# A change to a kernel

A Trainium2 kernel in Tile for eight cores. Each change is traced through the code before it is run; then its result is given, and at the end why.

## The reference

~~~python
import numpy as np
import jax
import jax.numpy as jnp
def _softmax(x, axis=-1):
    return jax.nn.softmax(x, axis=axis)
def _gelu(x):
    return jax.nn.gelu(x, approximate=True)
def _silu(x):
    return jax.nn.silu(x)
def _sigmoid(x):
    return jax.nn.sigmoid(x)
def _layernorm(x, axis=-1, eps=1e-05):
    m = jnp.mean(x, axis=axis, keepdims=True)
    v = jnp.var(x, axis=axis, keepdims=True)
    return (x - m) / jnp.sqrt(v + eps)
def _scatter_add(tgt, idx, src, axis=0):
    return tgt.at[idx].add(src)
def _segment_sum(src, seg, n):
    return jax.ops.segment_sum(src, seg, n)
kernel_name = 'mk_flamingo_gated_d1_seqx_r4_629428'
def setup_float32(seed: int=0):
    np.random.seed(seed)
    _w = jnp.asarray
    def _rec_inputs():
        import jax
        import jax.numpy as jnp
        _rk = jax.random.key(0)
        x = -0.0002928 + 1 * jax.random.normal(jax.random.fold_in(_rk, 1), (32, 256, 256), jnp.float32)
        _lenS = 256 - jax.random.randint(jax.random.fold_in(_rk, 7), (32,), 0, max(1, 256 // 4) + 1, jnp.int32)
        _lenS2 = 77 - jax.random.randint(jax.random.fold_in(_rk, 8), (32,), 0, max(1, 77 // 4) + 1, jnp.int32)
        _ctx_2048P = jax.random.normal(jax.random.fold_in(_rk, 11), (32, 16, 512), jnp.float32)
        _ctx_2048c = jax.random.dirichlet(jax.random.fold_in(_rk, 511), 0.3 * jnp.ones((16,), jnp.float32), (32, 77))
        _ctx_2048t = jnp.einsum('bsk,bkd->bsd', _ctx_2048c, _ctx_2048P)
        _ctx_2048t = _ctx_2048t * jax.lax.rsqrt(jnp.mean(jnp.square(_ctx_2048t)) + 1e-12) * 0.953939
        ctx_2048 = -0.000514642 + 1.00011 * (_ctx_2048t + 0.3 * jax.random.normal(jax.random.fold_in(_rk, 611), (32, 77, 512), jnp.float32))
        _g = jax.random.normal(jax.random.fold_in(_rk, 9001), (2, 1), jnp.float32)
        _g = jnp.sign(_g) * jnp.maximum(jnp.abs(_g), 1.0) + (_g == 0) * 1.0
        g_xattn = _g[0]
        g_ffn = _g[1]
        return (x, ctx_2048, g_xattn, g_ffn)
    x, ctx_2048, g_xattn, g_ffn = _rec_inputs()
    def _L0_xattn_setup():
        import jax, jax.numpy as jnp
        import numpy as np
        NUM_HEADS = 16
        key = jax.random.key(0)
        ks = jax.random.split(key, 5)
        dim = 256
        B, N, N_c = (4, 256, 64)
        x = jax.random.normal(ks[0], (B, N, dim), dtype=jnp.float32)
        context = jax.random.normal(ks[1], (B, N_c, 2 * dim), dtype=jnp.float32)
        w_qkv = jax.random.normal(ks[2], (3 * dim, dim), dtype=jnp.float32) * 0.02
        w_proj = jax.random.normal(ks[3], (dim, dim), dtype=jnp.float32) * 0.02
        b_proj = jax.random.normal(ks[4], (dim,), dtype=jnp.float32) * 0.02
        return {'x': x, 'context': context, 'w_qkv': w_qkv, 'w_proj': w_proj, 'b_proj': b_proj}
    _L0_xattn_all = _L0_xattn_setup()
    _L0_xattn_in = {k: v for k, v in _L0_xattn_all.items() if k in ('w_qkv', 'w_proj', 'b_proj')}
    del _L0_xattn_all
    def _L0_ffn_setup():
        import jax, jax.numpy as jnp
        import numpy as np
        NUM_EXPERTS = 8
        TOP_K = 2
        CAPACITY_FACTOR = 1.25
        key = jax.random.key(0)
        k1, k2, k3, k4, k5 = jax.random.split(key, 5)
        B, S, H, I, E = (4, 512, 256, 1024, NUM_EXPERTS)
        return {'hidden_states': jax.random.normal(k1, (B, S, H), dtype=jnp.float32), 'router_gate': jax.random.normal(k2, (H, E), dtype=jnp.float32) * 0.02, 'gate_w': jax.random.normal(k3, (E, H, I), dtype=jnp.float32) * 0.02, 'up_w': jax.random.normal(k4, (E, H, I), dtype=jnp.float32) * 0.02, 'down_w': jax.random.normal(k5, (E, I, H), dtype=jnp.float32) * 0.02}
    _L0_ffn_all = _L0_ffn_setup()
    _L0_ffn_in = {k: v for k, v in _L0_ffn_all.items() if k in ('router_gate', 'gate_w', 'up_w', 'down_w')}
    del _L0_ffn_all
    return {'x': x, 'ctx_2048': ctx_2048, 'g_xattn': g_xattn, 'g_ffn': g_ffn, 'L0_xattn_w_qkv': _L0_xattn_in['w_qkv'], 'L0_xattn_w_proj': _L0_xattn_in['w_proj'], 'L0_xattn_b_proj': _L0_xattn_in['b_proj'], 'L0_ffn_router_gate': _L0_ffn_in['router_gate'], 'L0_ffn_gate_w': _L0_ffn_in['gate_w'], 'L0_ffn_up_w': _L0_ffn_in['up_w'], 'L0_ffn_down_w': _L0_ffn_in['down_w']}
def reference_float32(x, ctx_2048, g_xattn, g_ffn, L0_xattn_w_qkv, L0_xattn_w_proj, L0_xattn_b_proj, L0_ffn_router_gate, L0_ffn_gate_w, L0_ffn_up_w, L0_ffn_down_w):
    import jax
    import jax.numpy as jnp
    def _L0_xattn_ref(x, context, w_qkv, w_proj, b_proj):
        import jax, jax.numpy as jnp
        import numpy as np
        NUM_HEADS = 16
        B, N, C = x.shape
        H = NUM_HEADS
        D = C // H
        scale = D ** (-0.5)
        qkv = (x @ w_qkv.T).reshape(B, N, 3, H, D).transpose(2, 0, 3, 1, 4)
        q, k, v = (qkv[0], qkv[1], qkv[2])
        N_c = context.shape[1]
        kv = context.reshape(B, N_c, 2, H, D).transpose(2, 0, 3, 1, 4)
        extra_k, extra_v = (kv[0], kv[1])
        k = jnp.concatenate([extra_k, k], axis=2)
        v = jnp.concatenate([extra_v, v], axis=2)
        dtype = q.dtype
        attn = jnp.einsum('bhnd,bhmd->bhnm', q * scale, k).astype(jnp.float32)
        attn = jax.nn.softmax(attn, axis=-1).astype(dtype)
        out = jnp.einsum('bhnm,bhmd->bhnd', attn, v)
        out = out.transpose(0, 2, 1, 3).reshape(B, N, C)
        return out @ w_proj.T + b_proj
    def _L0_ffn_ref(hidden_states, router_gate, gate_w, up_w, down_w):
        import jax, jax.numpy as jnp
        import numpy as np
        NUM_EXPERTS = 8
        TOP_K = 2
        CAPACITY_FACTOR = 1.25
        B, S, H = hidden_states.shape
        E = router_gate.shape[1]
        K = TOP_K
        x = hidden_states.reshape(-1, H)
        T = x.shape[0]
        cap = int(CAPACITY_FACTOR * ((T * K + E - 1) // E))
        probs = jax.nn.softmax(x @ router_gate, axis=-1)
        topw, topi = jax.lax.top_k(probs, K)
        topw = topw / (topw.sum(-1, keepdims=True) + 1e-09)
        gates = jnp.zeros((T, E), x.dtype).at[jnp.arange(T)[:, None], topi].set(topw)
        top_g, tok_idx = jax.lax.top_k(gates.T, cap)
        xe = x[tok_idx]
        h = jax.nn.silu(jnp.einsum('ech,ehi->eci', xe, gate_w)) * jnp.einsum('ech,ehi->eci', xe, up_w)
        ye = jnp.einsum('eci,eih->ech', h, down_w) * top_g[..., None]
        out = jnp.zeros_like(x).at[tok_idx.reshape(-1)].add(ye.reshape(-1, H))
        return out.reshape(B, S, H)
    x = x + jnp.tanh(g_xattn[0]) * _L0_xattn_ref(_layernorm(x, axis=-1), ctx_2048, L0_xattn_w_qkv, L0_xattn_w_proj, L0_xattn_b_proj)
    x = x + jnp.tanh(g_ffn[0]) * _L0_ffn_ref(_layernorm(x, axis=-1), L0_ffn_router_gate, L0_ffn_gate_w, L0_ffn_up_w, L0_ffn_down_w)
    return x
_drawn_inputs = setup_float32
def setup_float32(seed=0):
    import zlib
    import numpy as np
    out = dict(_drawn_inputs(seed))
    spreads = {}
    factors = {'L0_xattn_w_qkv': 8.0,
     'L0_xattn_b_proj': 3.784,
     'L0_ffn_router_gate': 8.693,
     'ctx_2048': 8.0,
     'L0_ffn_gate_w': 2.671}
    for name, (base, spread) in spreads.items():
        noise = np.random.default_rng([zlib.crc32(name.encode()), seed]).standard_normal(out[name].shape)
        drawn = base * np.exp(spread * noise) if base else spread * noise
        out[name] = jnp.asarray(drawn.astype(out[name].dtype))
    for name, factor in factors.items():
        out[name] = (out[name] * factor).astype(out[name].dtype)
    return out
def setup_inputs():
    return {k: jnp.asarray(v).astype(jnp.bfloat16) for k, v in setup_float32(0).items()}
def reference(**inputs):
    out = reference_float32(**{k: v.astype(jnp.float32) for k, v in inputs.items()})
    return jax.tree.map(lambda v: v.astype(jnp.bfloat16), out)
~~~

## The kernel

This version passes the check below. Parts that the changes do not touch are left out, as marked.

~~~python
import concourse.bass as bass
import concourse.tile as tile
from concourse import mybir
BF = mybir.dt.bfloat16
F32 = mybir.dt.float32
I32 = mybir.dt.int32
U32 = mybir.dt.uint32
AF = mybir.ActivationFunctionType
ALU = mybir.AluOpType
AX = mybir.AxisListType
ALL = [list(range(8))]
MESH = ("core_a", "core_b", "hbm")
NB, NQ, NCX, NH = 4, 256, 77, 16
# ... lines 14 to 19 stand in the diff
    nc = tc.nc
    x, ctx = ins["x"], ins["ctx_2048"]
    wqkv, wproj, bproj = ins["L0_xattn_w_qkv"], ins["L0_xattn_w_proj"], ins["L0_xattn_b_proj"]
    rgate, gw, uw, dw = ins["L0_ffn_router_gate"], ins["L0_ffn_gate_w"], ins["L0_ffn_up_w"], ins["L0_ffn_down_w"]
    out = outs[0]
    xd = [nc.dram_tensor(f"xd{h}", [8 * 512, ROW], I32) for h in range(2)]
    y2 = [nc.dram_tensor(f"y2{h}", [1024, 256], BF) for h in range(2)]
    from contextlib import ExitStack
    es = ExitStack()
    cs = es.enter_context(tc.tile_pool(name="cs", bufs=1))
    wk = es.enter_context(tc.tile_pool(name="wk", bufs=2))
    psm = es.enter_context(tc.tile_pool(name="psm", bufs=1, space=bass.MemoryType.PSUM))
    prs = ExitStack()
    ats = ExitStack()
    at = ats.enter_context(tc.tile_pool(name="at", bufs=1))
    aw = ats.enter_context(tc.tile_pool(name="aw", bufs=2))
# ... lines 36 to 42 stand in the diff
        turn[kind] += 1
        return tiles[turn[kind] % len(tiles)]
    def bigt():
        return take("big", bigs)
    def bank(kind, shape, dt):
        t = take(kind, kinds[kind])[:]
        if dt != F32:
            t = t.bitcast(dt)
        n = 1
        for d in shape[1:]:
            n *= d
        t = t[:, 0:n]
        if len(shape) == 3:
            t = t.rearrange("p (a b) -> p a b", a=shape[1])
        return t
    def misc(shape, dt):
        return bank("misc", shape, dt)
    def sco(shape, dt):
        return bank("sco", shape, dt)
    xb = cs.tile([128, 8, 256], BF, name="xb")
    wqn = pr.tile([128, 6, 256], BF, name="wqn")
    wpn = pr.tile([128, 2, 256], BF, name="wpn")
    cx = pr.tile([128, NB, 512], BF, name="cx")
    gb = cs.tile([1, 2], BF, name="gb")
    bp = cs.tile([1, 256], BF, name="bp")
    rg = cs.tile([128, 2, 8], BF, name="rg")
    nc.sync.dma_start(out=xb[:, 0:2], in_=x[0:1].rearrange("b (q p) c -> p (b q) c", p=128))
    nc.scalar.dma_start(out=gb[:, 0:1], in_=ins["g_xattn"][:].unsqueeze(0))
    nc.scalar.dma_start(out=gb[:, 1:2], in_=ins["g_ffn"][:].unsqueeze(0))
    nc.sync.dma_start(out=wqn[:], in_=wqkv[:, :].rearrange("(m p) c -> p m c", p=128))
    nc.sync.dma_start(out=xb[:, 2:8], in_=x[1:4].rearrange("b (q p) c -> p (b q) c", p=128))
    nc.sync.dma_start(out=cx[0:NCX], in_=ctx[:, :, :].rearrange("b s d -> s b d"))
    nc.scalar.dma_start(out=bp[:], in_=bproj[:].unsqueeze(0))
    nc.sync.dma_start(out=wpn[:], in_=wproj[:, :].rearrange("(m p) c -> p m c", p=128))
    nc.scalar.dma_start(out=rg[:], in_=rgate[:, :].rearrange("(k p) e -> p k e", p=128))
    gt = cs.tile([1, 2], F32, name="gt")
    nc.scalar.activation(gt[:], gb[:], AF.Tanh)
    NE = 6
    def load_expert(pool, e):
        g = pool.tile([128, 2, 1024], BF, name=f"wg{e}")
        u = pool.tile([128, 2, 1024], BF, name=f"wu{e}")
        d = pool.tile([128, 8, 256], BF, name=f"wd{e}")
        nc.sync.dma_start(out=g[:], in_=gw[e].rearrange("(k p) i -> p k i", p=128))
        nc.sync.dma_start(out=u[:], in_=uw[e].rearrange("(k p) i -> p k i", p=128))
        nc.sync.dma_start(out=d[:], in_=dw[e].rearrange("(k p) c -> p k c", p=128))
        return g, u, d
    ident = cs.tile([128, 128], BF, name="ident")
    upper = cs.tile([128, 128], BF, name="upper")
    ones = cs.tile([128, 128], BF, name="ones")
    mhalf = cs.tile([128, 8], F32, name="mhalf")
    onef = cs.tile([1, 128], F32, name="onef")
    wqT = pr.tile([128, 2, 4, 4, 32], BF, name="wqT")
    wkT = pr.tile([128, 2, 4, 4, 32], BF, name="wkT")
    nc.vector.memset(wqT[:], 0.0)
    nc.vector.memset(wkT[:], 0.0)
    nc.vector.memset(onef[:], 1.0)
    nc.gpsimd.memset(ones[:], 1.0)
    nc.gpsimd.affine_select(out=ident[:], in_=ones[:], compare_op=ALU.is_equal, fill=0.0, base=0, pattern=[[-1, 128]], channel_multiplier=1)
    nc.gpsimd.memset(mhalf[:], -0.5)
    cp = pr.tile([128, NB, 16, 32], BF, name="cp")
    nc.gpsimd.memset(cp[:], 0.0)
    for g in range(4):
        nc.gpsimd.memset(cp[:, :, 4 * g:4 * g + 4, 16 + g:17 + g], 1.0)
    V = [at.tile([128, 3, 16, 17], BF, name=f"V{b}") for b in range(NB)]
    for b in range(NB):
        nc.gpsimd.memset(V[b][:, :, :, 16:17], 1.0)
    NMP = 3
    mpad = [at.tile([128, 4, 32], BF, name=f"mpad{i}") for i in range(NMP)]
    for i in range(NMP):
        nc.gpsimd.memset(mpad[i][:], 0.0)
    oc = cs.tile([128, 4, 1], F32, name="oc")
    nc.vector.tensor_reduce(out=oc[:, :, 0], in_=ident[:].rearrange("p (j d) -> p d j", d=32)[:, 16:20], axis=AX.X, op=ALU.add)
    x1 = cs.tile([128, 8, 256], F32, name="x1")
    xnT = pr.tile([128, 2, 1024], BF, name="xnT")
    qT = at.tile([128, 4, 1024], BF, name="qT")
    kT = [at.tile([128, 4, 336], BF, name=f"kT{b}") for b in range(NB)]
    wvT = pr.tile([128, 2, 256], BF, name="wvT")
    wpT = at.tile([128, 2, 256], BF, name="wpT")
    tg = cs.tile([128, 2], F32, name="tg")
    def norm_scales(srcs, pool, name):
        n = len(srcs)
        st = pool.tile([128, n, 6], F32, name="st" + name, bufs=1)
        mv = pool.tile([128, n, 2], F32, name="mv" + name, bufs=1)
        for i, s in enumerate(srcs):
            nc.vector.bn_stats(st[:, i], s)
        for i in range(n):
            nc.vector.bn_aggr(mv[:, i], st[:, i])
        nc.vector.tensor_scalar(mv[:, :, 1:2], mv[:, :, 1:2], 1e-5, None, ALU.add)
        nc.gpsimd.tensor_tensor(mv[:, :, 1], mv[:, :, 1], mhalf[:, 0:n], ALU.pow)
        return mv
    def weights(ms):
        for m in ms:
            pt = misc([128, 2, 128], BF)
            for k in range(2):
                nc.tensor.transpose(pt[:, k], wqn[:, m, k * 128:(k + 1) * 128], ident[:])
            src = pt[:].rearrange("p k (g j d) -> p k g j d", g=2, j=4)
            if m < 2:
                for k in range(2):
                    nc.scalar.mul(wqT[:, k, 2 * m:2 * m + 2, :, 0:16], src[:, k], 0.25)
            elif m < 4:
                for k in range(2):
                    nc.vector.tensor_copy(wkT[:, k, 2 * (m - 2):2 * (m - 2) + 2, :, 0:16], src[:, k])
            else:
                nc.scalar.copy(wvT[:, :, (m - 4) * 128:(m - 3) * 128], pt[:])
    def weights_proj():
        for m in range(2):
            pt = misc([128, 2, 128], BF)
            for k in range(2):
# ... lines 151 to 157 stand in the diff
            nc.vector.tensor_scalar(xn[:], xb[:, t], mv[:, i0 + qt, 0:1], mv[:, i0 + qt, 1:2], ALU.subtract, ALU.mult)
            for k in range(2):
                nc.tensor.transpose(pt[:, k, qt], xn[:, k * 128:(k + 1) * 128], ident[:])
# ... lines 161 to 167 stand in the diff
        nc.gpsimd.tensor_copy(V[b][0:NCX, 2, :, 0:16], cx[0:NCX, b, 256:512].rearrange("p (h d) -> p h d", d=16))
    def prep_qk(b, w, isk):
        tk = slice(b * 256, (b + 1) * 256)
        p = bigt()
        for g in range(4):
            for k in range(2):
                nc.tensor.matmul(p[:, g // 2, (g % 2) * 256:(g % 2 + 1) * 256], lhsT=w[:, k, g].rearrange("p j d -> p (j d)"), rhs=xnT[:, k, tk], start=k == 0, stop=k == 1)
        pv = p[:].rearrange("p a (g n) -> p (a g) n", g=2)
        if isk:
            nc.vector.tensor_tensor(kT[b][:, :, 0:256], pv, oc[:].to_broadcast([128, 4, 256]), ALU.add)
        else:
            nc.scalar.copy(qT[:, :, tk], pv)
    def prep_v(b):
        p = sco([128, 2, 256], F32)
        for qt in range(2):
            for k in range(2):
                nc.tensor.matmul(p[:, qt], lhsT=xnT[:, k, b * 256 + qt * 128:b * 256 + (qt + 1) * 128], rhs=wvT[:, k], start=k == 0, stop=k == 1)
        nc.scalar.copy(V[b][:, 0:2, :, 0:16], p[:].rearrange("p t (h d) -> p t h d", d=16))
    qas, pss, pcs = {}, {}, {}
    def s1(b, qt, u):
        t = 2 * b + qt
        tok = slice(t * 128, (t + 1) * 128)
        mp = mpad[u % NMP]
        kb = kT[b]
        for jp in range(2):
            ss = [sco([128, 4, NCX], F32) for _ in range(2)]
            for g in range(4):
                for jj in range(2):
                    r = slice(32 * (2 * jp + jj), 32 * (2 * jp + jj) + 32)
# ... lines 197 to 207 stand in the diff
        pc = aw.tile([128, 2, 2, 512], BF, name="pc")
        pss[u], pcs[u] = ps, pc
        for jp in range(2):
            rr = [slice(32 * (2 * jp + jj), 32 * (2 * jp + jj) + 32) for jj in range(2)]
            for gp in range(2):
                s = bigt()
                for gg in range(2):
                    for kt in range(2):
                        for jj in range(2):
                            c = (gg * 2 + kt) * 128
                            nc.tensor.matmul(s[:, jj, c:c + 128], lhsT=kb[rr[jj], 2 * gp + gg, kt * 128:(kt + 1) * 128], rhs=qa[rr[jj], 2 * gp + gg, :], start=True, stop=True)
                nc.scalar.activation(ps[:, jp, gp], s[:], AF.Exp)
                yield
            s = bigt()
            for g in range(4):
                for jj in range(2):
                    nc.tensor.matmul(s[0:NCX, jj, g * 128:(g + 1) * 128], lhsT=kb[rr[jj], g, 256:256 + NCX], rhs=qa[rr[jj], g, :], start=True, stop=True)
            nc.scalar.activation(pc[0:NCX, jp], s[0:NCX], AF.Exp)
            yield
# ... lines 227 to 233 stand in the diff
                for kt in range(2):
# ... lines 235 to 261 stand in the diff
    prep_ctx(1)
    prep_qk(1, wqT, 0)
# ... lines 264 to 269 stand in the diff
    nc.gpsimd.iota(iota512[:], pattern=[[512, 8]], base=0, channel_multiplier=0, allow_small_or_imprecise_dtypes=True)
    blank = pr.tile([128, 2, ROW], I32, name="blank")
    nc.gpsimd.memset(blank[:], 0)
    nc.gpsimd.memset(blank[:, :, 128:129], OOB)
    rows = [cs.tile([128, 4, 2, ROW], I32, name=f"row{h}") for h in range(2)]
    for h in range(2):
        nc.gpsimd.iota(rows[h][:, :, :, 128], pattern=[[256, 4], [128, 2]], base=0, channel_multiplier=1)
    sgs = [cs.tile([128, 2, CAP], BF, name=f"sg{i}") for i in range(3)]
    for t in sgs:
        nc.gpsimd.memset(t[:], 0.0)
    W = [load_expert(cs, e) for e in range(3)]
    for h in range(2):
        for e in range(8):
            nc.sync.dma_start(out=xd[h][e * 512:e * 512 + 256, :].rearrange("(c p) w -> p c w", p=128), in_=blank[:])
    W += [load_expert(cs, e) for e in range(3, NE)]
    tgp = misc([128, 2], F32)
    nc.tensor.matmul(tgp[:], lhsT=onef[:], rhs=gt[:], start=True, stop=True)
    nc.vector.tensor_copy(tg[:], tgp[:])
    tbp = misc([128, 256], F32)
    nc.tensor.matmul(tbp[:], lhsT=ones[0:1, :], rhs=bp[:], start=True, stop=True)
    tgb = cs.tile([128, 256], F32, name="tgb")
    nc.vector.tensor_scalar(tgb[:], tbp[:], tg[:, 0:1], None, ALU.mult)
# ... lines 292 to 400 stand in the diff
    every = [[ev.tile([128, 8, 256], BF, name=f"every{h}{i}") for i in range(4)] for h in range(2)]
    gup = [(bigs[0][:, 0], bigs[0][:, 1]), (bigs[1][:, 0], bigs[1][:, 1]), (ones_[0][:], ones_[1][:])]
    turn["gu"] = 0
    seen = set()
# ... lines 405 to 412 stand in the diff
        h, e = items[i]
        xr = fw.tile([128, 2, ROW], I32, name="xr", bufs=5)
        ld = nc.sync.dma_start(out=xr[:], in_=xd[h][e * 512:e * 512 + CAP, :].rearrange("(c p) w -> p c w", p=128))
        after(ld, xdone[h])
        xrs[i] = xr
    def turned(i):
        pt = ones_[2][:].bitcast(BF)[:, 0:512].rearrange("p (k n) -> p k n", k=2)
        for c in range(2):
            xrb = xrs[i][:, c, 0:128].bitcast(BF)
            for k in range(2):
                nc.tensor.transpose(pt[:, k, c * 128:(c + 1) * 128], xrb[:, k * 128:(k + 1) * 128], ident[:])
        xT = fw.tile([128, 2, CAP], BF, name="xeT", bufs=3)
        nc.scalar.copy(xT[:], pt)
        xTs[i] = xT
    def gate_up(i, ip):
        h, e = items[i]
        if ip == 0:
            npe, nact = reg[h]
            r = nc.tensor.shape_register((e % 4) * 2), nc.tensor.shape_register((e % 4) * 2 + 1), nc.scalar.shape_register(e % 4)
            nc.tensor.move_shape([r[0], r[1]], [[(1, npe[e])], [(1, npe[8 + e])]])
            nc.scalar.move_shape([r[2]], [[(1, nact[e]), (CAP, 2)]])
            regs[i] = r
            hTs[i] = fw.tile([128, 8, CAP], BF, name="hT")
        r0, r1, ra = regs[i]
        turn["gu"] += 1
        q = turn["gu"] % 3
        first = ("gu", q) not in seen
        seen.add(("gu", q))
        xT, hT = xTs[i], hTs[i]
        for s in range(2):
            p = gup[q][s]
            w = W[e][s]
            for ii in range(2):
                ic = 2 * ip + ii
                for k in range(2):
                    o, xx = p[:, ii * CAP:(ii + 1) * CAP], xT[:, k]
                    if not first:
                        o, xx = o.shape_from_register(r0), xx.shape_from_register(r0)
                    nc.tensor.matmul(o, lhsT=w[:, k, ic * 128:(ic + 1) * 128], rhs=xx, start=k == 0, stop=k == 1)
        sg = take("sg", sgs)
        nc.scalar.activation(sg[:].shape_from_register(ra), gup[q][0].rearrange("p (a n) -> p a n", a=2).shape_from_register(ra), AF.Silu)
        nc.vector.tensor_tensor(hT[:, 2 * ip:2 * ip + 2], sg[:], gup[q][1].rearrange("p (a n) -> p a n", a=2), ALU.mult)
    def down(i):
        h, e = items[i]
        r1, hT = regs[i][1], hTs[i]
        yp = ones_[3][:].rearrange("p (c n) -> p c n", c=2)
        for c in range(2):
            for ic in range(8):
                o, r = yp[:, c], W[e][2][:, ic]
                if c and i:
                    o, r = o.shape_from_register(r1), r.shape_from_register(r1)
                nc.tensor.matmul(o, lhsT=hT[:, ic, c * 128:(c + 1) * 128], rhs=r, start=ic == 0, stop=ic == 7)
        ys = fw.tile([128, 2, 256], BF, name="ys", bufs=3)
        nc.scalar.copy(ys[:], yp)
        for c in range(2):
            scatter(ydone[h], y2[h], xrs[i][:, c, 128:129].bitcast(U32), ys[:, c], bounds_check=1023, oob_is_err=False)
    def combine(h):
        with tc.collective(replica_groups=ALL, shared_outs=[every[h][i][:] for i in range(4)], sems=4) as cc:
            incs = []
            for i in range(4):
                yt = fw.tile([128, 2, 256], BF, name="yt", bufs=4)
                ld = nc.sync.dma_start(out=yt[:], in_=y2[h][i * 256:(i + 1) * 256, :].rearrange("(k p) c -> p k c", p=128))
                after(ld, ydone[h])
                a = fw.tile([128, 256], F32, name="acc")
                fin = fw.tile([128, 256], BF, name="fin", bufs=4)
                nc.vector.scalar_tensor_tensor(out=a[:], in0=yt[:, 0], scalar=wts[h][:, i, 0:1], in1=x1[:, 2 * i + h], op0=ALU.mult, op1=ALU.add)
                nc.vector.scalar_tensor_tensor(out=fin[:], in0=yt[:, 1], scalar=wts[h][:, i, 1:2], in1=a[:], op0=ALU.mult, op1=ALU.add)
                incs.append(cc.remote_dma_broadcast_einops(every[h][i][:], fin[:], remote_sem=cc.sems[i], repeat="R p f -> S p R f"))
            for i in range(4):
                cc.wait_inc(cc.sems[i], incs[i], acquire=[every[h][i][:]])
        for i in range(4):
            nc.sync.dma_start(out=out[:, h * 128:(h + 1) * 128, :].rearrange("(r i) p c -> p r i c", i=4)[:, :, i], in_=every[h][i][:])
    counts(0)
    for i in range(4):
        fetch(i)
    turned(0)
    for i in range(16):
        if i == 8:
            counts(1)
        for ip in range(4):
# ... lines 493 to 503 left out
    es.close()
~~~

## The check

Each version is built for the chip and then run in the instruction-level simulator with its race detector on. The run must end, and the outputs must be finite and agree with the reference within bounds. A version can fail by a data race, a semaphore race, a deadlock, NaN or inf, wrong values, a read of memory that it has not written, or a refusal by the build. The simulator fills memory that was never written with NaN and refuses most reads of bytes that still belong to an earlier tile. Tile gives a tile its slot at its first write; tiles of one tag take their slots in the order in which the code first writes them, while other ready work may be reordered; a deadlock over slots is found when the kernel is built. The race detector takes semaphore waits and drains, with what follows from them, as order. Queue order serves between TensorE's matmuls and transposes, except in the row-tile case below; on another engine it does not order a compute instruction's write after an earlier compute instruction's read, whatever the distance. It also counts as data races, when nothing orders them, two engines on one PSUM bank and 32-partition quadrant, reads included; two matmuls from different row tiles of one tiling mode into one bank and quadrant; and two Pool instructions in which different Q7 cores both read or both write the same 16 partitions, the cores being counted from each operand's start partition. A wait on an engine's compute instruction covers its earlier compute instructions. Most reads of SBUF or PSUM bytes last written under another tensor's name are refused, padding included.

## Change 1, to the kernel above

~~~diff
--- before.py
+++ after.py
@@ -14,6 +14,7 @@
 ROW = 129
 CAP = 256
 OOB = 1 << 20
+CLAMPED = "DVE clamped the counts to 4..CAP when it wrote them"
 def input_shard_spec():
     return {"x": (MESH, None, None), "ctx_2048": (MESH, None, None)}
 def kernel(tc, ins, outs):
@@ -36,7 +37,7 @@
     pr = prs.enter_context(tc.tile_pool(name="pr", bufs=1, side="right"))
     bigs = [psm.tile([128, 2, 512], F32, name=f"bg{i}") for i in range(2)]
     ones_ = [psm.tile([128, 512], F32, name=f"ms{i}") for i in range(4)]
-    kinds = {"big": bigs, "sco": ones_[0:2], "misc": ones_[2:4], "gu": None}
+    kinds = {"big": bigs, "sco": ones_[0:2], "misc": ones_[2:4], "m0": ones_[2:3], "m1": ones_[3:4]}
     turn = {k: 0 for k in kinds}
     turn["sg"] = 0
     def take(kind, tiles):
@@ -151,7 +152,7 @@
                 nc.tensor.transpose(pt[:, k], wpn[:, m, k * 128:(k + 1) * 128], ident[:])
             nc.scalar.copy(wpT[:, :, m * 128:(m + 1) * 128], pt[:])
     def normed(b, mv, i0):
-        pt = misc([128, 2, 2, 128], BF) if False else bank("misc", [128, 512], BF).rearrange("p (k q n) -> p k q n", k=2, q=2)
+        pt = bank("m1", [128, 512], BF).rearrange("p (k q n) -> p k q n", k=2, q=2)
         for qt in range(2):
             t = 2 * b + qt
             xn = aw.tile([128, 256], BF, name="xn")
@@ -161,7 +162,7 @@
         nc.scalar.copy(xnT[:, :, b * 256:(b + 1) * 256].rearrange("p k (q n) -> p k q n", q=2), pt)
     def prep_ctx(b):
         nc.vector.tensor_copy(cp[0:NCX, b, :, 0:16], cx[0:NCX, b, 0:256].rearrange("p (h d) -> p h d", d=16))
-        pt = misc([128, 4, 80], BF)
+        pt = bank("m1", [128, 4, 80], BF)
         for g in range(4):
             nc.tensor.transpose(pt[:, g, 0:NCX], cp[0:NCX, b, 4 * g:4 * g + 4].rearrange("p j d -> p (j d)"), ident[0:NCX, 0:NCX])
         nc.vector.tensor_copy(kT[b][:, :, 256:256 + NCX], pt[:, :, 0:NCX])
@@ -197,11 +198,13 @@
                     nc.tensor.matmul(ss[jj][:, g], lhsT=qT[r, g, tok], rhs=kb[r, g, 256:256 + NCX], start=True, stop=True)
             for jj in range(2):
                 nc.vector.tensor_reduce(out=mp[:, 2 * jp + jj, 16:20], in_=ss[jj], axis=AX.X, op=ALU.max, negate=True)
-        mt = misc([128, 1, 128], F32)
+            yield
+        mt = bank("m1", [128, 1, 128], F32)
         nc.tensor.matmul(mt[:, 0], lhsT=mp[:].rearrange("p j d -> p (j d)"), rhs=ident[:], start=True, stop=True)
         qa = aw.tile([128, 4, 128], BF, name="qa", bufs=3)
         nc.vector.tensor_tensor(qa[:], mt.to_broadcast([128, 4, 128]), qT[:, :, tok], ALU.add)
         qas[u] = qa
+        yield
     def s2(b, qt, u):
         kb, qa = kT[b], qas[u]
         ps = aw.tile([128, 2, 2, 2, 512], BF, name="ps")
@@ -227,7 +230,7 @@
     def s3(b, qt, u):
         t = 2 * b + qt
         vb, ps, pc = V[b], pss[u], pcs[u]
-        o = misc([128, 16, 17], F32)
+        o = bank("m0", [128, 16, 17], F32)
         for g in range(4):
             for j in range(4):
                 h = 4 * g + j
@@ -235,27 +238,131 @@
                     c = ((g % 2) * 2 + kt) * 128
                     nc.tensor.matmul(o[:, h], lhsT=ps[:, j // 2, g // 2, j % 2, c:c + 128], rhs=vb[:, kt, h], start=kt == 0, stop=False)
                 nc.tensor.matmul(o[:, h], lhsT=pc[0:NCX, j // 2, j % 2, g * 128:(g + 1) * 128], rhs=vb[0:NCX, 2, h], start=False, stop=True)
+            if g == 1:
+                yield
         rc = aw.tile([128, 16, 1], F32, name="rc")
         nc.vector.reciprocal(rc[:], o[:, :, 16:17])
         on = aw.tile([128, 16, 16], BF, name="on")
         nc.vector.tensor_tensor(on[:], o[:, :, 0:16], rc[:].to_broadcast([128, 16, 16]), ALU.mult)
+        yield
         onf = on[:].rearrange("p h d -> p (h d)")
-        pt = misc([128, 2, 128], BF)
+        pt = bank("m0", [128, 2, 128], BF)
         for k in range(2):
             nc.tensor.transpose(pt[:, k], onf[:, k * 128:(k + 1) * 128], ident[:])
         oT = aw.tile([128, 2, 128], BF, name="oT")
         nc.vector.tensor_copy(oT[:], pt[:])
-        pp = misc([128, 256], F32)
+        yield
+        pp = bank("m0", [128, 256], F32)
         for k in range(2):
             nc.tensor.matmul(pp[:], lhsT=oT[:, k], rhs=wpT[:, k], start=k == 0, stop=k == 1)
         nc.vector.scalar_tensor_tensor(out=x1[:, t], in0=pp[:], scalar=tg[:, 0:1], in1=x1[:, t], op0=ALU.mult, op1=ALU.add)
+        nc.vector.bn_stats(rst[qt][:, b], x1[:, t])
+        nc.vector.bn_aggr(rmv[qt][:, b], rst[qt][:, b])
+        yield
+    rst = [cs.tile([128, 4, 6], F32, name=f"rst{h}") for h in range(2)]
+    rmv = [cs.tile([128, 4, 2], F32, name=f"rmv{h}") for h in range(2)]
+    mall = [cs.tile([128, 4, 2, 8], BF, name=f"mall{h}") for h in range(2)]
+    msum = [cs.tile([128, 4, 8], BF, name=f"msum{h}") for h in range(2)]
+    lgs = [cs.tile([128, 4, 8], F32, name=f"lg{h}") for h in range(2)]
+    mx8 = [cs.tile([128, 4, 8], F32, name=f"mx{h}") for h in range(2)]
+    SYNC = mybir.DependencyInfo(mybir.DependencyClass.Sync, mybir.DependencyReason.DATA)
+    def scatter(done, dst, idx, src, **kw):
+        i = nc.gpsimd.indirect_dma_start(out=dst[:, :], out_offset=bass.IndirectOffsetOnAxis(ap=idx, axis=0), in_=src, in_offset=None, **kw).ins
+        for o in done:
+            tc.declare_no_dep(i, o, reason="distinct rows")
+        done.append(i)
+    def after(inst, done):
+        for o in done:
+            tc.add_manual_dep(inst.ins, o.name, SYNC, reason="scattered rows")
+    xdone = [[], []]
+    ydone = [[], []]
+    def route(h):
+        mv = rmv[h]
+        nc.vector.tensor_scalar(mv[:, :, 1:2], mv[:, :, 1:2], 1e-5, None, ALU.add)
+        nc.gpsimd.tensor_tensor(mv[:, :, 1], mv[:, :, 1], mhalf[:, 0:4], ALU.pow)
+        yield
+        yield
+        for b in range(4):
+            r0 = rows[h][:, b, 0, 0:128].bitcast(BF)
+            nc.vector.tensor_scalar(r0, x1[:, 2 * b + h], mv[:, b, 0:1], mv[:, b, 1:2], ALU.subtract, ALU.mult)
+            nc.gpsimd.tensor_copy(rows[h][:, b, 1, 0:128], rows[h][:, b, 0, 0:128])
+            if b == 1:
+                yield
+        yield
+        pt = bank("m1", [128, 2, 512], BF)
+        for b in range(4):
+            r0 = rows[h][:, b, 0, 0:128].bitcast(BF)
+            for k in range(2):
+                nc.tensor.transpose(pt[:, k, b * 128:(b + 1) * 128], r0[:, k * 128:(k + 1) * 128], ident[:])
+        xT = wk.tile([128, 2, 512], BF, name="xT", bufs=1)
+        nc.vector.tensor_copy(xT[:], pt[:])
+        yield
+        lp = bank("m1", [128, 4, 8], F32)
+        for b in range(4):
+            for k in range(2):
+                nc.tensor.matmul(lp[:, b], lhsT=xT[:, k, b * 128:(b + 1) * 128], rhs=rg[:, k], start=k == 0, stop=k == 1)
+        lg = lgs[h]
+        nc.vector.tensor_copy(lg[:], lp[:])
+        ix = wk.tile([128, 4, 8], U32, name="ix")
+        for b in range(4):
+            nc.vector.max(mx8[h][:, b], lg[:, b])
+        for b in range(4):
+            nc.vector.max_index(ix[:, b], mx8[h][:, b], lg[:, b])
+        ixf = wk.tile([128, 4, 2, 1], F32, name="ixf")
+        nc.vector.tensor_copy(ixf[:, :, :, 0], ix[:, :, 0:2])
+        i8 = iota8[:].rearrange("p (a b e) -> p a b e", a=1, b=1).to_broadcast([128, 4, 2, 8])
+        nc.vector.tensor_tensor(mall[h][:], ixf[:].to_broadcast([128, 4, 2, 8]), i8, ALU.is_equal)
+        nc.vector.tensor_tensor(msum[h][:], mall[h][:, :, 0], mall[h][:, :, 1], ALU.add)
+        yield
+        pos = bank("m1", [128, 5, 8], F32)
+        for b in range(5):
+            if b < 4:
+                nc.tensor.matmul(pos[:, b], lhsT=upper[:], rhs=msum[h][:, b], start=True, stop=b == 0)
+            for i in range(b):
+                nc.tensor.matmul(pos[:, b], lhsT=ones[:], rhs=msum[h][:, i], start=b == 4 and i == 0, stop=i == b - 1)
+        pb = wk.tile([128, 4, 1, 8], F32, name="pb")
+        i512 = iota512[:].rearrange("p (a e) -> p a e", a=1).to_broadcast([128, 4, 8])
+        nc.vector.tensor_tensor(pb[:, :, 0], pos[:, 0:4], i512, ALU.add)
+        cf = wk.tile([1, 16], F32, name="cf")
+        nc.vector.tensor_scalar(cf[:, 0:8], pos[0:1, 4], 8.0, float(CAP), ALU.max, ALU.min)
+        nc.vector.tensor_scalar(cf[:, 8:16], pos[0:1, 4], 128.0, 252.0, ALU.is_gt, ALU.mult)
+        sl = wk.tile([128, 4, 2, 8], F32, name="sl")
+        nc.vector.tensor_tensor(sl[:], mall[h][:], pb[:].to_broadcast([128, 4, 2, 8]), ALU.mult)
+        of = wk.tile([128, 8], F32, name="of")
+        nc.vector.tensor_reduce(out=of[:].rearrange("p (a b) -> p a b", a=4), in_=sl[:], axis=AX.X, op=ALU.add)
+        oi = wk.tile([128, 8], U32, name="oi")
+        nc.vector.tensor_copy(oi[:], of[:])
+        nc.vector.tensor_scalar(cf[:, 8:16], cf[:, 8:16], 4.0, None, ALU.add)
+        nc.vector.tensor_copy(cnti[h][:, 0:16], cf[:, 0:16])
+        for b in range(4):
+            for k in range(2):
+                scatter(xdone[h], xd[h], oi[:, 2 * b + k:2 * b + k + 1], rows[h][:, b, k])
+        yield
+        gates(h)
+        yield
+    cnti = [cs.tile([1, 16], I32, name=f"cnti{h}") for h in range(2)]
+    wts = [cs.tile([128, 4, 2], F32, name=f"wts{h}") for h in range(2)]
+    def gates(h):
+        d = wk.tile([128, 4, 8], F32, name="d")
+        nc.vector.tensor_tensor(d[:], mx8[h][:], mx8[h][:, :, 0:1].to_broadcast([128, 4, 8]), ALU.subtract)
+        if h:
+            nc.gpsimd.tensor_tensor(d[:].rearrange("p a e -> p (a e)"), ebase[:], d[:].rearrange("p a e -> p (a e)"), ALU.pow)
+        else:
+            nc.scalar.activation(d[:], d[:], AF.Exp)
+        z = wk.tile([128, 4, 1], F32, name="z")
+        nc.vector.tensor_reduce(out=z[:, :, 0], in_=d[:], axis=AX.X, op=ALU.add)
+        nc.vector.tensor_scalar(z[:], z[:], 1e-9, 1.0, ALU.mult, ALU.add)
+        nc.vector.tensor_tensor(z[:], z[:], d[:, :, 1:2], ALU.add)
+        nc.vector.reciprocal(z[:], z[:])
+        nc.vector.tensor_scalar(z[:], z[:], tg[:, 1:2], None, ALU.mult)
+        nc.vector.tensor_tensor(wts[h][:], d[:, :, 0:2], z[:].to_broadcast([128, 4, 2]), ALU.mult)
     mv0 = norm_scales([xb[:, 0], xb[:, 1]], aw, "a")
+    mv1 = norm_scales([xb[:, t] for t in range(2, 8)], aw, "b")
     weights([0, 1, 2, 3])
     normed(0, mv0, 0)
     prep_qk(0, wqT, 0)
     prep_ctx(0)
     prep_qk(0, wkT, 1)
-    mv1 = norm_scales([xb[:, t] for t in range(2, 8)], aw, "b")
     weights([4, 5])
     prep_v(0)
     normed(1, mv1, 0)
@@ -264,6 +371,8 @@
     prep_qk(1, wkT, 1)
     prep_v(1)
     nc.gpsimd.affine_select(out=upper[:], in_=ones[:], compare_op=ALU.is_gt, fill=0.0, base=0, pattern=[[1, 128]], channel_multiplier=-1)
+    ebase = cs.tile([128, 32], F32, name="ebase")
+    nc.gpsimd.memset(ebase[:], 2.718281828459045)
     iota8 = cs.tile([128, 8], F32, name="iota8")
     iota512 = cs.tile([128, 8], F32, name="iota512")
     nc.gpsimd.iota(iota8[:], pattern=[[1, 8]], base=0, channel_multiplier=0, allow_small_or_imprecise_dtypes=True)
@@ -292,109 +401,64 @@
     for t in range(8):
         nc.gpsimd.tensor_tensor(x1[:, t], xb[:, t], tgb[:], ALU.add)
     weights_proj()
-    mall = [cs.tile([128, 4, 2, 8], BF, name=f"mall{h}") for h in range(2)]
-    msum = [cs.tile([128, 4, 8], BF, name=f"msum{h}") for h in range(2)]
-    lgs = [cs.tile([128, 4, 8], F32, name=f"lg{h}") for h in range(2)]
-    mx8 = [cs.tile([128, 4, 8], F32, name=f"mx{h}") for h in range(2)]
-    SYNC = mybir.DependencyInfo(mybir.DependencyClass.Sync, mybir.DependencyReason.DATA)
-    def scatter(done, dst, idx, src, **kw):
-        i = nc.gpsimd.indirect_dma_start(out=dst[:, :], out_offset=bass.IndirectOffsetOnAxis(ap=idx, axis=0), in_=src, in_offset=None, **kw).ins
-        for o in done:
-            tc.declare_no_dep(i, o, reason="distinct rows")
-        done.append(i)
-    def after(inst, done):
-        for o in done:
-            tc.add_manual_dep(inst.ins, o.name, SYNC, reason="scattered rows")
-    xdone = [[], []]
-    ydone = [[], []]
-    def route(h):
-        mv = norm_scales([x1[:, 2 * b + h] for b in range(4)], wk, "r")
-        pt = misc([128, 2, 512], BF)
-        for b in range(4):
-            r0 = rows[h][:, b, 0, 0:128].bitcast(BF)
-            r1 = rows[h][:, b, 1, 0:128].bitcast(BF)
-            nc.vector.tensor_scalar(r0, x1[:, 2 * b + h], mv[:, b, 0:1], mv[:, b, 1:2], ALU.subtract, ALU.mult)
-            nc.vector.tensor_copy(r1, r0)
-            for k in range(2):
-                nc.tensor.transpose(pt[:, k, b * 128:(b + 1) * 128], r0[:, k * 128:(k + 1) * 128], ident[:])
-        xT = wk.tile([128, 2, 512], BF, name="xT", bufs=1)
-        nc.vector.tensor_copy(xT[:], pt[:])
-        lp = misc([128, 4, 8], F32)
-        for b in range(4):
-            for k in range(2):
-                nc.tensor.matmul(lp[:, b], lhsT=xT[:, k, b * 128:(b + 1) * 128], rhs=rg[:, k], start=k == 0, stop=k == 1)
-        lg = lgs[h]
-        nc.vector.tensor_copy(lg[:], lp[:])
-        ix = wk.tile([128, 4, 8], U32, name="ix")
-        for b in range(4):
-            nc.vector.max(mx8[h][:, b], lg[:, b])
-        for b in range(4):
-            nc.vector.max_index(ix[:, b], mx8[h][:, b], lg[:, b])
-        ixf = wk.tile([128, 4, 2, 1], F32, name="ixf")
-        nc.vector.tensor_copy(ixf[:, :, :, 0], ix[:, :, 0:2])
-        i8 = iota8[:].rearrange("p (a b e) -> p a b e", a=1, b=1).to_broadcast([128, 4, 2, 8])
-        nc.vector.tensor_tensor(mall[h][:], ixf[:].to_broadcast([128, 4, 2, 8]), i8, ALU.is_equal)
-        nc.vector.tensor_tensor(msum[h][:], mall[h][:, :, 0], mall[h][:, :, 1], ALU.add)
-        pos = misc([128, 5, 8], F32)
-        for b in range(5):
-            if b < 4:
-                nc.tensor.matmul(pos[:, b], lhsT=upper[:], rhs=msum[h][:, b], start=True, stop=b == 0)
-            for i in range(b):
-                nc.tensor.matmul(pos[:, b], lhsT=ones[:], rhs=msum[h][:, i], start=b == 4 and i == 0, stop=i == b - 1)
-        pb = wk.tile([128, 4, 1, 8], F32, name="pb")
-        i512 = iota512[:].rearrange("p (a e) -> p a e", a=1).to_broadcast([128, 4, 8])
-        nc.vector.tensor_tensor(pb[:, :, 0], pos[:, 0:4], i512, ALU.add)
-        cf = wk.tile([1, 16], F32, name="cf")
-        nc.vector.tensor_scalar(cf[:, 0:8], pos[0:1, 4], 8.0, float(CAP), ALU.max, ALU.min)
-        nc.vector.tensor_scalar(cf[:, 8:16], pos[0:1, 4], 128.0, 252.0, ALU.is_gt, ALU.mult)
-        sl = wk.tile([128, 4, 2, 8], F32, name="sl")
-        nc.vector.tensor_tensor(sl[:], mall[h][:], pb[:].to_broadcast([128, 4, 2, 8]), ALU.mult)
-        of = wk.tile([128, 8], F32, name="of")
-        nc.vector.tensor_reduce(out=of[:].rearrange("p (a b) -> p a b", a=4), in_=sl[:], axis=AX.X, op=ALU.add)
-        oi = wk.tile([128, 8], U32, name="oi")
-        nc.vector.tensor_copy(oi[:], of[:])
-        nc.vector.tensor_scalar(cf[:, 8:16], cf[:, 8:16], 4.0, None, ALU.add)
-        nc.vector.tensor_copy(cnti[h][:, 0:16], cf[:, 0:16])
-        for b in range(4):
-            for k in range(2):
-                scatter(xdone[h], xd[h], oi[:, 2 * b + k:2 * b + k + 1], rows[h][:, b, k])
-    cnti = [cs.tile([1, 16], I32, name=f"cnti{h}") for h in range(2)]
-    wts = [cs.tile([128, 4, 2], F32, name=f"wts{h}") for h in range(2)]
-    def gates(h):
-        d = wk.tile([128, 4, 8], F32, name="d")
-        nc.vector.tensor_tensor(d[:], mx8[h][:], mx8[h][:, :, 0:1].to_broadcast([128, 4, 8]), ALU.subtract)
-        nc.scalar.activation(d[:], d[:], AF.Exp)
-        z = wk.tile([128, 4, 1], F32, name="z")
-        nc.vector.tensor_reduce(out=z[:, :, 0], in_=d[:], axis=AX.X, op=ALU.add)
-        nc.vector.tensor_scalar(z[:], z[:], 1e-9, 1.0, ALU.mult, ALU.add)
-        nc.vector.tensor_tensor(z[:], z[:], d[:, :, 1:2], ALU.add)
-        nc.vector.reciprocal(z[:], z[:])
-        nc.vector.tensor_scalar(z[:], z[:], tg[:, 1:2], None, ALU.mult)
-        nc.vector.tensor_tensor(wts[h][:], d[:, :, 0:2], z[:].to_broadcast([128, 4, 2]), ALU.mult)
+    def prep(b):
+        normed(b, mv1, 2 * (b - 1))
+        yield
+        prep_ctx(b)
+        yield
+        prep_qk(b, wqT, 0)
+        yield
+        prep_qk(b, wkT, 1)
+        yield
+        prep_v(b)
+        yield
+    def step(gen):
+        if gen is not None:
+            next(gen, None)
+    def drain(gen):
+        for _ in gen:
+            pass
+    MANUAL = {mybir.EngineType.PE, mybir.EngineType.Activation, mybir.EngineType.DVE}
     units = [(b, h) for h in range(2) for b in range(NB)]
-    s1(0, 0, 0)
-    for u in range(10):
+    drain(s1(0, 0, 0))
+    last = None
+    mans = ExitStack()
+    mans.enter_context(tc.manual_schedule(engines=MANUAL))
+    extra = None
+    for u in range(8):
+        f = s2(*units[u], u)
+        n1 = s1(*units[u + 1], u + 1) if u < 7 else None
         if u < 2:
-            b = u + 2
-            normed(b, mv1, 2 * (b - 1))
-            prep_ctx(b)
-            prep_qk(b, wqT, 0)
-            prep_qk(b, wkT, 1)
-            prep_v(b)
-        if u + 1 < 8:
-            s1(*units[u + 1], u + 1)
-        if u < 8:
-            for _ in s2(*units[u], u):
-                pass
-        if 1 <= u <= 8:
-            s3(*units[u - 1], u - 1)
+            extra = prep(u + 2)
+        elif u == 5:
+            extra = route(0)
+        step(f)
+        step(n1)
+        step(extra)
+        step(f)
+        step(n1)
+        step(extra)
+        step(f)
+        step(last)
+        step(extra)
+        step(f)
+        step(n1)
+        step(last)
+        step(f)
+        step(last)
+        step(extra)
+        step(f)
+        step(last)
+        step(extra)
+        last = s3(*units[u], u)
         if u == 1:
             prs.close()
             wl = es.enter_context(tc.tile_pool(name="wl", bufs=1, side="right", reuse_waits="tile"))
             W += [load_expert(wl, e) for e in range(NE, 8)]
-        if u == 4 or u == 8:
-            route(u // 4 - 1)
-            gates(u // 4 - 1)
+    drain(extra)
+    drain(last)
+    mans.close()
+    drain(route(1))
     ats.close()
     ev = es.enter_context(tc.tile_pool(name="ev", bufs=1, reuse_waits="tile"))
     fw = es.enter_context(tc.tile_pool(name="fw", bufs=2, reuse_waits="tile"))
@@ -405,8 +469,8 @@
     items = [(h, e) for h in range(2) for e in range(8)]
     reg = {}
     def counts(h):
-        _, npe = nc.values_load_multi_w_load_instructions(cnti[h][0:1, 0:16], engines=[mybir.EngineType.PE], min_val=4, max_val=CAP)
-        _, nact = nc.values_load_multi_w_load_instructions(cnti[h][0:1, 0:8], engines=[mybir.EngineType.Activation], min_val=4, max_val=CAP)
+        _, npe = nc.values_load_multi_w_load_instructions(cnti[h][0:1, 0:16], engines=[mybir.EngineType.PE], min_val=4, max_val=CAP, skip_runtime_bounds_check_because=CLAMPED)
+        _, nact = nc.values_load_multi_w_load_instructions(cnti[h][0:1, 0:8], engines=[mybir.EngineType.Activation], min_val=4, max_val=CAP, skip_runtime_bounds_check_because=CLAMPED)
         reg[h] = npe, nact
     xrs, xTs, hTs, regs = {}, {}, {}, {}
     def fetch(i):
~~~

### Trace

1. Hunks in order.
 - `CLAMPED` is a string constant.
 - `kinds` gains `m0` (`ones_[2]`) and `m1` (`ones_[3]`) and loses `gu`.
 - `normed` and `prep_ctx` move to `m1`.
 - `s1` becomes a generator with `mt` on `m1`.
 - `s3` becomes a generator on `m0` and adds `bn_stats`/`bn_aggr` into `rst`, `rmv`.
 - `route` and its tiles move up. `route` yields, uses `m1`, and copies the second row on Pool as I32.
 - `gates(1)` uses a Pool `pow` with `ebase`.
 - `mv1` is computed earlier.
 - The unit loop becomes interleaved steps inside `tc.manual_schedule` for PE, Activation and DVE.
 - `counts` skips the runtime bounds check.

2. Names. Is `turn["gu"]` lost with the `gu` kind? `gate_up` does `turn["gu"] += 1`, but `turn["gu"] = 0` stands before it. `rows`, `upper`, `iota8`, `iota512`, `ebase` and `cnti` are closure names, and all are bound before the first `next` on `route`, which comes in trip 5. Closed.

3. Count of `s2`. Each `jp` yields after `gp` 0, after `gp` 1 and after the context part, so 6 yields in all. The loop body has six `step(f)`, so the last Exp of unit u is issued in trip u.
 - `s1` yields after `jp` 0, after `jp` 1 and after `qas[u] = qa`, so 3. There are three `step(n1)`.
 - `s3` yields at `g == 1`, after `on`, after `oT` and at the end, so 4. There are four `step(last)`.
 - Trip 0: `qas[0]` comes from `drain(s1(0, 0, 0))`, and `last` is None.
 - Trip 7: `n1` is None, `last` is s3 of unit 6, and unit 7 is finished by `drain(last)`.
 No segment is left unissued.

4. Order of `prep`. It yields 5 times, and a trip has five `step(extra)`. Trip 0 issues all of `prep(2)`, and trip 1 all of `prep(3)`. `s1` of unit 2 starts in trip 1 and reads `kT[2]`, written in trip 0. `s1` of unit 3 starts in trip 2, after `prep(3)`. `prs.close()` ends trip 1, after the final reads of `wqT`, `wkT`, `wvT`, `cp`, `cx` and `xnT` have been issued. The `wl` loads are on sync, which is not in `MANUAL`, and depend only on earlier work, those readers included. No cycle appears.

5. Order of `route(0)`. It has 8 yields: 5 steps in trip 5 and 3 in trip 6. It needs `x1[:, 2 * b]` and `rmv[0][:, b]` for b = 0..3. Unit 3 is (3, 0), and its `s3` runs in trip 4, so all four are written. `route(1)` follows `drain(last)`, so unit 7 has written `rmv[1][:, 3]`.

6. Can fixed order plus slots deadlock? `ps` and `pc` have 2 slots. Trip u first writes `ps` of unit u; unit u-2 was read by `s3` in trip u-1, earlier in every fixed queue. `qa` has 3 slots, and only units u and u+1 are live. `mpad[u % 3]` is reused three units later. `rc`, `on` and `oT` have one live instance each, and `xn` two. `xT` (bufs=1) is read by PE in the next segment of `route(0)`, well before `route(1)` writes it. In `gates(0)`, DVE waits on the ACT Exp, which waits on the earlier DVE subtract: forward only.

7. PSUM bank `m0` across yields. `o` is half filled at `g == 1`, then other matmuls run. Does any of them clear its bits? Between the two halves of `o` the users are `big` and `m1`; `misc` was last used by `weights_proj`, whose ACT copies precede. The Trainium skill's PSUM page says a first matmul clears its whole bank over its quadrants. Within `o` each head's three matmuls are consecutive, and the yield falls after a finished head (h = 7), so nothing pending is lost. `pt` and `pp` then reuse the same tile after the DVE reads.

8. Bank `m1`. `normed` (ACT reads), `prep_ctx` (DVE reads), `mt` (DVE), and `pt`, `lp` and `pos` of `route` (DVE). Each tenant writes and is read inside one segment, and all are one tile whose accesses are tracked. `pt` is 2 x 512 bf16 = 2048 bytes, exactly a bank. `pos` chains finish one column group before the next starts, and b = 4 has `start` at i = 0.

9. Row tiles. In `s1` jj 0 and 1 go to two different `sco` banks. `prep_v` takes one bank and swaps the parity, yet still leaves two distinct banks per pair. A bank's reuse at another row tile (rows 0, then 64) waits on the DVE `tensor_reduce`, which waits on the older matmuls. In `s2`, `s[:, jj]` gives each row tile its own bank, and reuse waits on the Exp. The context part writes partitions 0 to 76 only, and its Exp reads the same. `prep_qk` taking a `big` tile in between only shifts the alternation.

10. Pool copy: `nc.gpsimd.tensor_copy(rows[h][:, b, 1, 0:128], rows[h][:, b, 0, 0:128])` on I32, where the old code copied bf16. If the value went through fp32, 24 bits would survive and the low bf16 of each word would be damaged. The Trainium skill's VectorE page describes the bf16-as-INT32 copy as the same bytes moved; its GPSIMD page says elementwise arithmetic computes in fp32, and does not say so of a same-dtype copy. This stays a residual risk for wrong values. The operands are both SBUF from partition 0, and the DVE write precedes through the tile. Column 128 was filled by the iota.

11. `gates(1)`: `d` [128, 4, 8] flattens to [128, 32], matching `ebase`, which a memset fills before. Pool touches SBUF only. The base is e and the exponents are at most 0, so results lie in (0, 1], close to Exp's. `bn_stats` takes 256 fp32 and writes 6, as `st` held; `bn_aggr` writes 2. Route then adds 1e-5 and takes the power -0.5, the same arithmetic as `norm_scales`.

12. Counts. `cf[:, 0:8]` lies in 8..256; `cf[:, 8:16]` is 4 or 256. Both lie inside 4..256, so the skipped check would never have fired. The load still reads `cnti`, written by DVE.

13. Moving `mv1` up only makes DVE wait sooner on the load of `xb[:, 2:8]`, which depends on nothing computed. Space grows by `ebase` 128 B plus `rst` and `rmv` 256 B, less the old statistics tiles: a few hundred bytes.

14. Weighing. No ordering fault, missing write or cycle is found. The riskiest access is the shared `m0`/`m1` reuse across yields under fixed order; it closes because each `m1` tenant is consumed in its own segment and no generator but `s3` takes `m0`. The I32 Pool copy remains the one numeric doubt, ahead of the unseen details of `manual_schedule`. The forecast is a pass.

Verdict before the run: it passes the check (chance of passing: 80 in 100).

### Result

The version passed the check.

## Why change 1 passed

A near version produced NaN or inf:

~~~text
concourse.bass_interp.WorkerFailure: Worker process crashed during simulation: 1 (exit code 1), 2 (exit code 1), 3 (exit code 1), 4 (exit code 1), 5 (exit code 1), 6 (exit code 1), 7 (exit code 1), 8 (exit code 1)
Worker 1 raised bass_rust.NonfiniteError: rc_1475 has 12544 nonfinite elements, 38.28125%
(The other workers' errors are in this exception's `raised`, and on stderr.)
~~~

From that version to this one (the hunks that bear on the fault; 5 others are left out):

~~~diff
--- before.py
+++ after.py
@@ -38,5 +38,5 @@
     bigs = [psm.tile([128, 2, 512], F32, name=f"bg{i}") for i in range(2)]
     ones_ = [psm.tile([128, 512], F32, name=f"ms{i}") for i in range(4)]
-    kinds = {"big": bigs, "sco": ones_[0:2], "misc": ones_[2:4], "gu": None}
+    kinds = {"big": bigs, "sco": ones_[0:2], "misc": ones_[2:4], "m0": ones_[2:3], "m1": ones_[3:4]}
     turn = {k: 0 for k in kinds}
     turn["sg"] = 0
@@ -200,5 +200,5 @@
                 nc.vector.tensor_reduce(out=mp[:, 2 * jp + jj, 16:20], in_=ss[jj], axis=AX.X, op=ALU.max, negate=True)
             yield
-        mt = misc([128, 1, 128], F32)
+        mt = bank("m1", [128, 1, 128], F32)
         nc.tensor.matmul(mt[:, 0], lhsT=mp[:].rearrange("p j d -> p (j d)"), rhs=ident[:], start=True, stop=True)
         qa = aw.tile([128, 4, 128], BF, name="qa", bufs=3)
@@ -231,5 +231,5 @@
         t = 2 * b + qt
         vb, ps, pc = V[b], pss[u], pcs[u]
-        o = misc([128, 16, 17], F32)
+        o = bank("m0", [128, 16, 17], F32)
         for g in range(4):
             for j in range(4):
@@ -298,10 +298,9 @@
         nc.vector.tensor_copy(xT[:], pt[:])
         yield
-        lp = misc([128, 4, 8], F32)
+        lp = bank("m1", [128, 4, 8], F32)
         for b in range(4):
             for k in range(2):
                 nc.tensor.matmul(lp[:, b], lhsT=xT[:, k, b * 128:(b + 1) * 128], rhs=rg[:, k], start=k == 0, stop=k == 1)
         lg = lgs[h]
-        yield
         nc.vector.tensor_copy(lg[:], lp[:])
         ix = wk.tile([128, 4, 8], U32, name="ix")
@@ -316,5 +315,5 @@
         nc.vector.tensor_tensor(msum[h][:], mall[h][:, :, 0], mall[h][:, :, 1], ALU.add)
         yield
-        pos = misc([128, 5, 8], F32)
+        pos = bank("m1", [128, 5, 8], F32)
         for b in range(5):
             if b < 4:
@@ -322,5 +321,4 @@
             for i in range(b):
                 nc.tensor.matmul(pos[:, b], lhsT=ones[:], rhs=msum[h][:, i], start=b == 4 and i == 0, stop=i == b - 1)
-        yield
         pb = wk.tile([128, 4, 1, 8], F32, name="pb")
         i512 = iota512[:].rearrange("p (a e) -> p a e", a=1).to_broadcast([128, 4, 8])
~~~

The easiest break is `o` in `s3`: after `if g == 1` it stays half filled across a `yield`, while other generators write PSUM. `"m0": ones_[2:3], "m1": ones_[3:4]` keeps it right: only `s3` takes `m0`, and its four steps end before the next `s3` starts.

The near version rotated both banks through `misc`. Its extra yield after the `lp` matmuls put the `pos` take at trip 6's third `step(extra)`, between the halves of `o`. The takes then run `o`, `pos`, `mt`, so `mt` returns to `o`'s bank (likely trip 6; the message names only `rc`).

The numbers match. `mt` overwrites columns 0 to 127. The denominators at 17h+16 fall there for h = 0 to 6: seven heads. `mt` is the transposed `mp`, nonzero only where d is 16 to 19, so 16 partitions are nonzero and 112 are zero. 7 × 112 = 784 infinite reciprocals, read 16 times through the broadcast: 12544 of 32768, or 38.28125%.

The rule comes from the code: `take` hands out an alias of a persistent tile, and ordering accesses by address does not preserve a value that is still needed. The later yield before `pb` exposed `pos` similarly to `s3`'s `pt` (not run).

The trace in hindsight. The forecast was right. Steps 7 and 8 decide it: `m0` has no foreign tenant while `o` is open, and every `m1` tenant is consumed in its own segment. Step 14 ranks that reuse as the riskiest access. Recounted: six `s2` yields, three in `s1`, four in `s3`, five in `prep`, eight in `route`, split five and three over trips 5 and 6. Step 10's doubt over the I32 Pool copy is settled for the simulator only; the chip's handling was not run. Step 14 leaves unseen `manual_schedule` details open; the run shows they did no harm here.

To carry over. When straight code becomes interleaved generators, list every PSUM value live across a `yield` and count the rotating-bank takes issued before its last read; give a long-lived value a bank that no other generator takes.
